# A change to a kernel

A Trainium2 kernel in raw Bass. Each change is traced through the code before it is run; then its result is given, and at the end why.

## The inputs

From the reference program:

~~~python
kernel_name = 'mk_xattn_ffn_d1_seqx_r8_73a04c'
~~~

The reference program's inputs, by name, type and shape:

~~~text
x: float32 [4, 256, 256]
ctx_2048: float32 [4, 64, 256]
L0_ffn_w_gate: float32 [1024, 256]
L0_ffn_w_up: float32 [1024, 256]
L0_ffn_w_down: float32 [256, 1024]
L0_ffn_ln_weight: float32 [1024]
~~~

## The kernel

This version passes the check below. Parts that the changes do not touch are left out, as marked.

~~~python
from contextlib import ExitStack
import concourse.bass as bass
from concourse import mybir
ALU = mybir.AluOpType
ACT = mybir.ActivationFunctionType
AX = mybir.AxisListType
F32 = mybir.dt.float32
BF16 = mybir.dt.bfloat16
U32 = mybir.dt.uint32
P = 128
HEADS = 16
LN_EPS = 1e-5
RMS_EPS = 1e-6
QUANT_EPS = 1e-5
QMAX = 127.0
MASKED = -10000.0
MAGIC = 1.5 * 2.0**23
def xattn_bitnet_ffn(nc: bass.Bass, x: bass.AP, ctx_kv: bass.AP, w_gate: bass.AP, w_up: bass.AP,
                     w_down: bass.AP, ln_w: bass.AP, out: bass.AP):
    B, S, D = x.shape
    SK = ctx_kv.shape[1]
    I = w_gate.shape[0]
    HD = D // HEADS
    SCALE = float(HD) ** -0.5
    T = B * S // P
    PAIRS = B // 2
    NLN = T - PAIRS
    HH = D // P
    HPH = HEADS // HH
    G = P // 32
    C = I // P
    HV = HD + 1
    assert (B, S, SK, D, T, HH, G, C) == (4, 256, 64, 256, 8, 2, 4, 8) and SK * HH == P
# ... lines 34 to 42 stand in the diff
        def sem(name):
            return stack.enter_context(nc.semaphore(name))
# ... lines 45 to 51 stand in the diff
        lnw = sb("lnw", [P, I])
        absum = sb("absum", [P, 6])
        wmean = sb("wmean", [P, 3])
        wscale = sb("wscale", [P, 3])
# ... lines 56 to 75 stand in the diff
        mv = sb("mv", [P, T + PAIRS, 2])
        vpe = sb("vpe", [P, T + PAIRS])
        rstd = sb("rstd", [P, T + PAIRS])
        half = sb("half", [P, T])
        mhalf = sb("mhalf", [P, T + PAIRS])
        amax = sb("amax", [P, T])
        inv_s = sb("inv_s", [P, T])
        s_x = sb("s_x", [P, T])
        cn = sb("cn", [P, T])
        cgu = sb("cgu", [P, 2, T])
        n_x = sb("n_x", [P, T, D], BF16)
        n_xt = sb("n_xt", [P, T, HH, P], BF16)
        sg = sb("sg", [P, 2, I])
        us = sb("us", [P, 3, I])
        hw = sb("hw", [P, 3, I])
        hr = sb("hr", [P, 2, I])
        n_h = sb("n_h", [P, 2, I], BF16)
        n_ht = sb("n_ht", [P, 2, C, P], BF16)
        sumsq = sb("sumsq", [P, T])
        msq = sb("msq", [P, T])
        hmax = sb("hmax", [P, T])
        floor_h = sb("floor_h", [P, T])
        den2 = sb("den2", [P, T, 2])
        rec2 = sb("rec2", [P, T, 2])
        cd = sb("cd", [P, T])
        wide = [stack.enter_context(nc.psum_tensor(f"wide{i}", [P, 2 * 512], F32)) for i in range(2)]
        gate_ps, up_ps = wide
        score_ps = [wide[i // 2][:, 512 * (i % 2):512 * (i % 2) + 512] for i in range(G)]
        ring = [stack.enter_context(nc.psum_tensor(f"ring{i}", [P, 512], F32)) for i in range(2)]
        acc_ps = [stack.enter_context(nc.psum_tensor(f"acc{i}", [P, 512], F32)) for i in range(2)]
        s_ctx = sem("s_ctx")
        s_xq = sem("s_xq")
        s_xf = sem("s_xf")
        s_xp = sem("s_xp")
        s_w = [sem(f"s_w{k}") for k in range(6)]
        s_lnw = sem("s_lnw")
        s_out = sem("s_out")
        const0 = sem("const0")
        const_pe = sem("const_pe")
        const_head = sem("const_head")
        const_pow = sem("const_pow")
        const_par = sem("const_par")
        const_mask = sem("const_mask")
        vbd_ready = sem("vbd_ready")
        vbar_ps = sem("vbar_ps")
        vbar_ready = sem("vbar_ready")
        y_ready = sem("y_ready")
        yq_ready = sem("yq_ready")
        st_ready = sem("st_ready")
        mv_ready = sem("mv_ready")
        vpe_ready = sem("vpe_ready")
        rstd_ready = sem("rstd_ready")
        xc_ready = sem("xc_ready")
# ... lines 129 to 148 stand in the diff
        nxt_ready = sem("nxt_ready")
        g_ps = sem("g_ps")
        u_ps = sem("u_ps")
        silu_ready = sem("silu_ready")
        us_ready = sem("us_ready")
        hw_ready = sem("hw_ready")
        hmax_ready = sem("hmax_ready")
        sq_ready = sem("sq_ready")
        rms_step = sem("rms_step")
        rms_ready = sem("rms_ready")
        rec_ready = sem("rec_ready")
        hr_ready = sem("hr_ready")
        nh_ready = sem("nh_ready")
        nht_ready = sem("nht_ready")
        down_ps = sem("down_ps")
        cd_ready = sem("cd_ready")
        o_ready = sem("o_ready")
        def filled(eng, name):
# ... lines 167 to 181 stand in the diff
                    src = (w_gate, w_up)[m].rearrange("(c p) h -> p c h", p=P)[:, C // 2 * k:C // 2 * (k + 1), :]
                    dst = wraw[m][:, n * k:n * (k + 1)].rearrange("p (c h) -> p c h", h=D)
                else:
                    src = w_down[P * k:P * (k + 1), :]
                    dst = wraw[m][:, n * k:n * (k + 1)]
# ... lines 187 to 201 stand in the diff
                if t < B:
                    sp.dma_start(out[t, 0:P, :], xs[:, t, :]).then_inc(s_out, 16)
                    n_out += 1
                else:
                    row, pr = (128, t - 4) if t < NLN else (192, t - 6)
                    for q in range(2):
                        sp.dma_start(out[2 * pr + q, row:row + 64, :], xs[64 * q:64 * q + 64, t, :]).then_inc(s_out, 16)
                        n_out += 1
            sp.wait_ge(s_out, 16 * n_out)
        @block.gpsimd
        def _(pool):
            steps = [0]
            def link(ins):
# ... lines 215 to 225 stand in the diff
            link(pool.memset(headsel[:, :], SCALE))
            link(pool.affine_select(out=headsel[:, :], in_=headsel[:, :], compare_op=ALU.is_ge, fill=0.0, base=0,
                                    pattern=[[-HD, HPH]], channel_multiplier=1))
            pool.affine_select(out=headsel[:, :], in_=headsel[:, :], compare_op=ALU.is_ge, fill=0.0, base=HD - 1,
                               pattern=[[HD, HPH]], channel_multiplier=-1).then_inc(const_head, 1)
            pool.memset(mhalf[:, :], -0.5).then_inc(const_pow, 1)
            pool.memset(half[:, :], 0.5).then_inc(const_pow, 1)
            pool.wait_ge(const_pow, 2)
            def rows_rstd(n, i0, k):
                pool.wait_ge(mv_ready, i0 + k if i0 >= PAIRS else k)
                pool.tensor_scalar(vpe[:, i0:i0 + k], mv[:, i0:i0 + k, 1], 1.0, LN_EPS,
                                   ALU.mult, ALU.add).then_inc(vpe_ready, 1)
                pool.wait_ge(vpe_ready, n + 1)
                pool.tensor_tensor(rstd[:, i0:i0 + k], vpe[:, i0:i0 + k], mhalf[:, i0:i0 + k],
                                   ALU.pow).then_inc(rstd_ready, 1)
            pool.memset(mval[:, :], MASKED).then_inc(const_mask, 1)
            link(pool.memset(masked[:, :], 1.0))
            link(pool.affine_select(out=masked[0:64, :], in_=masked[0:64, :], compare_op=ALU.is_gt, fill=0.0,
                                    base=0, pattern=[[1, SK]], channel_multiplier=-1))
            pool.affine_select(out=masked[64:P, :], in_=masked[64:P, :], compare_op=ALU.is_gt, fill=0.0,
                               base=0, pattern=[[1, SK]], channel_multiplier=-1).then_inc(const_mask, 1)
            pool.wait_ge(const_mask, 2)
            rows_rstd(0, 0, PAIRS)
# ... lines 249 to 326 stand in the diff
                if 2 * m + k >= 2:
# ... lines 328 to 391 stand in the diff
            def link(ins):
                steps[0] += 1
                ins.then_inc(chain, 1)
                dve.wait_ge(chain, steps[0])
            stats = [0]
            def row_stats(i, rows):
                dve.bn_stats(st6[:, i, :], rows).then_inc(st_ready, 1)
                stats[0] += 1
                dve.wait_ge(st_ready, stats[0])
                dve.bn_aggr(mv[:, i, :], st6[:, i, :]).then_inc(mv_ready, 1)
# ... lines 402 to 405 left out
            dve.tensor_reduce(parity[:, :], headsel[:, :].rearrange("p (i r) -> p r i", r=2), AX.X,
                              ALU.add).then_inc(const_par, 1)
            dve.wait_ge(rstd_ready, 1)
            dve.wait_ge(mv_ready, PAIRS)
            for pr in range(PAIRS):
# ... lines 411 to 444 stand in the diff
                                      ALU.subtract).then_inc(xc_ready, 1)
                dve.wait_ge(xc_ready, a + n)
                link(dve.tensor_reduce(amax[:, a:a + n], xc[:, a:a + n, :], AX.X, ALU.max, apply_absolute_value=True))
            def row_scales(g):
                a, n = GROUPS[g]
                r = slice(a, a + n)
                rs = rstd[:, PAIRS + a:PAIRS + a + n]
                dve.wait_ge(rstd_ready, g + 2)
# ... lines 453 to 459 stand in the diff
            def row_factors(g):
                a, n = GROUPS[g]
                r = slice(a, a + n)
                dve.wait_ge(wsc_ready, 4)
                for m in (GATE, UP):
                    dve.tensor_scalar(cgu[:, m, r], inv_s[:, r], wmean[:, m:m + 1], None,
                                      ALU.mult).then_inc(cgu_ready, 1)
            def rows_t(t):
# ... lines 468 to 475 stand in the diff
                link(dve.reciprocal(rden[:, pr, :], pv[:, :, HD]))
                dve.tensor_tensor(att[:, pr, :].rearrange("p (h v) -> p h v", v=HD), pv[:, :, 0:HD],
                                  rden[:, pr, :].rearrange("p (h a) -> p h a", a=1).broadcast_to([P, HEADS, HD]),
                                  ALU.mult).then_inc(yq_ready, 1)
# ... lines 480 to 532 stand in the diff
                    if k >= 3:
                        dve.wait_ge(sq_ready, k - 2)
# ... lines 535 to 559 stand in the diff
        def _(pe):
# ... lines 561 to 576 stand in the diff
            for pr in range(PAIRS):
                for h in range(HH):
# ... lines 579 to 597 stand in the diff
                pe.wait_ge(abs_ready, 2 * m + 2)
                for k in range(2):
                    last = pe.matmul(dst[:, 0:1], fillN[:, :], absum[:, 2 * m + k:2 * m + k + 1],
                                     start=(k == 0), stop=(k == 1))
                last.then_inc(ring_full, 1)
# ... lines 603 to 623 stand in the diff
                pe.wait_ge(nx_ready, t + 1)
                for h in range(HH):
                    last = pe.transpose(dst[:, P * h:P * (h + 1)], n_x[:, t, P * h:P * (h + 1)], identb[:, :])
# ... lines 627 to 694 stand in the diff
    import numpy as _np
    import concourse.bacc as _bacc
    from concourse import mybir as _mybir
# ... lines 698 to 704 left out
    for i, (shape, dtype) in enumerate(_OUTS):
# ... lines 706 to 711 left out
~~~

## The check

Each version is built for the chip and then run in the instruction-level simulator with its race detector on. The run must end, and the outputs must be finite and agree with the reference within bounds. A version can fail by a data race, a semaphore race, a deadlock, NaN or inf, wrong values, a read of memory that it has not written, or a refusal by the build. The simulator fills memory that was never written with NaN and refuses most reads of bytes that still belong to an earlier tile.

## Change 1, to the kernel above

~~~diff
--- before.py
+++ after.py
@@ -34,9 +34,9 @@
     WN = C * D
     INV_N = 1.0 / (I * D)
     GATE, UP, DOWN = range(3)
-    FILLS = ["kT", "qT", "mean0", "p0", "w00", "w01", "p1", "p2", "mean1", "p3", "w10", "w11",
-             "x0", "x1", "x2", "x3", "x4", "x5", "mean2", "w20", "w21", "x6", "x7"]
-    FILLS += [f"h{t}" for t in range(T)]
+    FILLS = ["kT", "qT", "mean0", "p0", "w00", "w01", "mean1", "p1", "p2", "w10", "w11", "p3",
+             "x0", "x1", "x2", "x3", "mean2", "x4", "x5", "w20", "w21", "h0", "h1", "x6", "x7"]
+    FILLS += [f"h{t}" for t in range(2, T)]
     with ExitStack() as stack:
         def sb(name, shape, dt=F32):
             return stack.enter_context(nc.sbuf_tensor(name, shape, dt))
@@ -45,7 +45,7 @@
         xs = sb("xs", [P, T, D])
         ys = sb("ys", [P, T, D])
         xc = sb("xc", [P, T, D])
-        ctxs = sb("ctxs", [P, B, P])
+        ctxs = sb("ctxs", [P, B, D])
         wraw = [sb(f"wraw{m}", [P, WN]) for m in range(3)]
         wtern = [sb(f"wtern{m}", [P, WN], BF16) for m in range(3)]
         w_t = [sb(f"w_t{m}", [P, HH, I] if m < DOWN else [P, C, D], BF16) for m in range(3)]
@@ -56,20 +56,20 @@
         junk = sb("junk", [P, 2, I])
         ident = sb("ident", [P, P])
         identb = sb("identb", [P, P], BF16)
-        avg = sb("avg", [P, HH, P])
+        avg = sb("avg", [P, P])
         fillN = sb("fillN", [P, P])
         headsel = sb("headsel", [P, HPH])
         parity = sb("parity", [P, 2])
         masked = sb("masked", [P, SK])
         mval = sb("mval", [P, 1])
-        k_t = sb("k_t", [P, B, P])
+        k_bd = sb("k_bd", [P, B * HH, 2, SK])
         qn = sb("qn", [P, PAIRS, D])
-        q_bd = sb("q_bd", [P, PAIRS * HH * 2, 2, SK])
+        q_t = sb("q_t", [P, PAIRS, HH, P])
         vbar = sb("vbar", [P, B, D])
-        v_bd = sb("v_bd", [P, B, HEADS, HV])
+        v_bd = sb("v_bd", [P, B, HEADS // 2, 2, HV])
         negmax = sb("negmax", [P, G, 2 * B])
-        probs = sb("probs", [P, G, 2 * B, SK])
-        p_t = sb("p_t", [P, G, B, P])
+        probs = sb("probs", [P, G, PAIRS * HH, 2 * SK])
+        p_t = sb("p_t", [P, G, PAIRS * HH, P])
         rden = sb("rden", [P, PAIRS, HEADS])
         att = sb("att", [P, PAIRS, D])
         st6 = sb("st6", [P, T + PAIRS, 6])
@@ -129,20 +129,20 @@
         chain = sem("chain")
         qn_ready = sem("qn_ready")
         ring_full = sem("ring_full")
-        ring_free = [sem(f"ring_free{i}") for i in range(2)]
-        kt_ready = sem("kt_ready")
-        qbd_ready = sem("qbd_ready")
+        kbd_ready = sem("kbd_ready")
+        qt_ready = sem("qt_ready")
         score_ready = sem("score_ready")
+        negmax_ready = sem("negmax_ready")
         centred = sem("centred")
         exp_ready = sem("exp_ready")
         pt_ready = sem("pt_ready")
         pv_ready = sem("pv_ready")
-        pv_free = sem("pv_free")
         abs_ready = sem("abs_ready")
         wsc_ready = sem("wsc_ready")
         wr_ready = sem("wr_ready")
         wt_ready = sem("wt_ready")
         wT_ready = sem("wT_ready")
+        cn_ready = sem("cn_ready")
         xr_ready = sem("xr_ready")
         cgu_ready = sem("cgu_ready")
         nx_ready = sem("nx_ready")
@@ -167,15 +167,23 @@
             eng.wait_ge(ring_full, FILLS.index(name) + 1)
         def bank(name):
             return ring[FILLS.index(name) % 2]
-        def freed(name):
-            return ring_free[FILLS.index(name) % 2]
+        READ = {"kT": (kbd_ready, 2), "qT": (qt_ready, 1)}
+        for m in range(3):
+            READ[f"mean{m}"] = (wsc_ready, 2 * m + 1)
+            for k in range(2):
+                READ[f"w{m}{k}"] = (wT_ready, 2 * m + k + 1)
+        for i in range(G):
+            READ[f"p{i}"] = (pt_ready, i + 1)
+        for t in range(T):
+            READ[f"x{t}"] = (nxt_ready, t + 1)
+            READ[f"h{t}"] = (nht_ready, t + 1)
         GROUPS = [(0, 4), (4, 2), (6, 2)]
         block = stack.enter_context(nc.Block())
         @block.sync
         def _(sp):
-            for h in range(HH):
-                sp.dma_start(ctxs[SK * h:SK * (h + 1), :, :],
-                             ctx_kv[:, :, P * h:P * (h + 1)].rearrange("b k d -> k b d")).then_inc(s_ctx, 16)
+            for par in range(2):
+                sp.dma_start(ctxs[SK * par:SK * (par + 1), :, :], ctx_kv.rearrange("b k d -> k b d")).then_inc(s_ctx, 16)
+            sp.dma_start(xs[:, 0:B, :], x[:, 0:P, :].rearrange("b p d -> p b d")).then_inc(s_xf, 16)
             def load_weight(m, k):
                 n = WN // 2
                 if m < DOWN:
@@ -187,15 +195,14 @@
                 sp.dma_start(dst, src).then_inc(s_w[2 * m + k], 16)
             load_weight(GATE, 0)
             load_weight(GATE, 1)
-            sp.dma_start(xs[:, 0:B, :], x[:, 0:P, :].rearrange("b p d -> p b d")).then_inc(s_xf, 16)
+            load_weight(UP, 0)
+            load_weight(UP, 1)
             for q in range(2):
                 sp.dma_start(xs[64 * q:64 * q + 64, 4:6, :],
                              x[q::2, 128:192, :].rearrange("r q d -> q r d")).then_inc(s_xp, 16)
-            load_weight(UP, 0)
-            load_weight(UP, 1)
+            sp.dma_start(lnw[:, :], ln_w.partition_broadcast(P)).then_inc(s_lnw, 16)
             load_weight(DOWN, 0)
             load_weight(DOWN, 1)
-            sp.dma_start(lnw[:, :], ln_w.partition_broadcast(P)).then_inc(s_lnw, 16)
             n_out = 0
             for t in range(T):
                 sp.wait_ge(o_ready, t + 1)
@@ -215,11 +222,7 @@
                 steps[0] += 1
                 ins.then_inc(const0, 1)
                 pool.wait_ge(const0, steps[0])
-            link(pool.memset(avg[:, :, :], 1.0 / SK))
-            link(pool.affine_select(out=avg[:, :, :], in_=avg[:, :, :], compare_op=ALU.is_ge, fill=0.0, base=0,
-                                    pattern=[[-SK, HH], [0, P]], channel_multiplier=1))
-            pool.affine_select(out=avg[:, :, :], in_=avg[:, :, :], compare_op=ALU.is_ge, fill=0.0, base=SK - 1,
-                               pattern=[[SK, HH], [0, P]], channel_multiplier=-1).then_inc(const_pe, 1)
+            pool.memset(avg[:, :], 0.5 / SK).then_inc(const_pe, 1)
             link(pool.memset(ident[:, :], 0.0))
             pool.affine_select(out=ident[:, :], in_=ident[:, :], compare_op=ALU.not_equal, fill=1.0, base=0,
                                pattern=[[-1, P]], channel_multiplier=1).then_inc(const_pe, 1)
@@ -249,78 +252,94 @@
             pool.memset(fillN[:, :], INV_N).then_inc(const_pe, 1)
             pool.wait_ge(const_pe, 2)
             pool.tensor_copy(identb[:, :], ident[:, :]).then_inc(const_pe, 1)
-            link(pool.memset(v_bd[:, :, :, :], 0.0))
-            pool.wait_ge(s_ctx, 16 * HH)
-            for h in range(HH):
-                rows, hs = slice(SK * h, SK * (h + 1)), slice(HPH * h, HPH * (h + 1))
-                pool.memset(v_bd[rows, :, hs, HD:HV], 1.0).then_inc(vbd_ready, 1)
+            pool.wait_ge(s_ctx, 32)
+            link(pool.memset(v_bd[:, :, :, :, :], 0.0))
+            for par in range(2):
+                rows = slice(SK * par, SK * (par + 1))
+                pool.memset(v_bd[rows, :, :, par, HD:HV], 1.0).then_inc(vbd_ready, 1)
                 for b in range(B):
-                    pool.tensor_copy(v_bd[rows, b, hs, 0:HD],
-                                     ctxs[rows, b, :].rearrange("p (h d) -> p h d", d=HD)).then_inc(vbd_ready, 1)
-                pool.wait_ge(vbd_ready, (B + 1) * (h + 1))
-            pool.wait_ge(vbar_ready, HH)
-            pool.wait_ge(s_xf, 16)
-            for b in range(B):
-                pool.tensor_tensor(ys[:, b, :], xs[:, b, :], vbar[:, b, :], ALU.add).then_inc(y_ready, 1)
-            pool.wait_ge(s_xp, 32)
-            for q in range(2):
-                r = slice(64 * q, 64 * q + 64)
-                for pr in range(PAIRS):
-                    pool.tensor_tensor(ys[r, 4 + pr, :], xs[r, 4 + pr, :], vbar[r, 2 * pr + q, :],
-                                       ALU.add).then_inc(y_ready, 1)
-                pool.wait_ge(y_ready, B + 2 * q + 2)
-            rows_rstd(1, PAIRS, 4)
-            rows_rstd(2, PAIRS + 4, 2)
+                    pool.tensor_copy(v_bd[rows, b, :, par, 0:HD],
+                                     ctxs[rows, b, :].rearrange("p (h r d) -> p h r d", r=2, d=HD)[:, :, par, :]
+                                     ).then_inc(vbd_ready, 1)
+                pool.wait_ge(vbd_ready, (B + 1) * (par + 1))
+            def add_mean(t):
+                pool.tensor_tensor(ys[:, t, :], xs[:, t, :], vbar[:, t, :], ALU.add).then_inc(y_ready, 1)
+            def add_mean_pairs():
+                pool.wait_ge(s_xp, 32)
+                for q in range(2):
+                    r = slice(64 * q, 64 * q + 64)
+                    for pr in range(PAIRS):
+                        pool.tensor_tensor(ys[r, 4 + pr, :], xs[r, 4 + pr, :], vbar[r, 2 * pr + q, :],
+                                           ALU.add).then_inc(y_ready, 1)
+                    pool.wait_ge(y_ready, B + 2 * q + 2)
+            def scale_rows(t):
+                pool.wait_ge(cn_ready, [i for i, (a, n) in enumerate(GROUPS) if a <= t][-1] + 1)
+                pool.tensor_scalar(xc[:, t, :], xc[:, t, :], cn[:, t:t + 1], MAGIC,
+                                   ALU.mult, ALU.add).then_inc(xr_ready, 1)
             def round_rows(t):
                 pool.wait_ge(xr_ready, t + 1)
                 pool.tensor_scalar(n_x[:, t, :], xc[:, t, :], 1.0, -MAGIC, ALU.mult, ALU.add).then_inc(nx_ready, 1)
-            for t in range(NLN):
+            def round_weight(m, k):
+                n = WN // 2
+                pool.wait_ge(wr_ready, 2 * m + k + 1)
+                pool.tensor_scalar(wtern[m][:, n * k:n * (k + 1)], wraw[m][:, n * k:n * (k + 1)], -MAGIC, 1.0,
+                                   ALU.add, ALU.min).then_inc(wt_ready, 1)
+            pool.wait_ge(vbar_ready, HH)
+            pool.wait_ge(s_xf, 16)
+            for t in range(B):
+                add_mean(t)
+            rows_rstd(1, PAIRS, 4)
+            round_weight(GATE, 0)
+            round_weight(GATE, 1)
+            for t in range(B):
                 round_rows(t)
-            rows_rstd(3, PAIRS + 6, 2)
-            for t in range(NLN, T):
+            round_weight(UP, 0)
+            round_weight(UP, 1)
+            add_mean_pairs()
+            rows_rstd(2, PAIRS + 4, 2)
+            for t in range(B, NLN):
+                scale_rows(t)
+            for t in range(B, NLN):
                 round_rows(t)
+            round_weight(DOWN, 0)
+            round_weight(DOWN, 1)
             pool.wait_ge(s_lnw, 16)
-            for k in range(T + 2):
-                if k < T:
-                    pool.wait_ge(us_ready, k + 1)
-                    if k >= 3:
-                        pool.wait_ge(hr_ready, k - 2)
-                    pool.tensor_tensor(hw[:, k % 3, :], us[:, k % 3, :], lnw[:, :], ALU.mult).then_inc(hw_ready, 1)
-                if 1 <= k <= T:
-                    t = k - 1
-                    pool.wait_ge(sq_ready, t + 1)
-                    pool.tensor_scalar(msq[:, t:t + 1], sumsq[:, t:t + 1], 1.0 / I, RMS_EPS,
-                                       ALU.mult, ALU.add).then_inc(rms_step, 1)
-                    pool.wait_ge(rms_step, t + 1)
-                    pool.tensor_tensor(den2[:, t, 1:2], msq[:, t:t + 1], half[:, 0:1], ALU.pow).then_inc(rms_ready, 1)
-                    pool.wait_ge(rms_ready, 2 * t + 1)
-                    pool.tensor_scalar(floor_h[:, t:t + 1], den2[:, t, 1:2], QUANT_EPS / QMAX, 0.0,
-                                       ALU.mult, ALU.add).then_inc(rms_ready, 1)
-                if k >= 2:
-                    t = k - 2
-                    pool.wait_ge(hr_ready, t + 1)
-                    if t >= 2:
-                        pool.wait_ge(ring_full, FILLS.index(f"h{t - 2}") + 1)
-                    pool.tensor_scalar(n_h[:, t % 2, :], hr[:, t % 2, :], 1.0, -MAGIC,
-                                       ALU.mult, ALU.add).then_inc(nh_ready, 1)
+            for k in range(T):
+                pool.wait_ge(us_ready, k + 1)
+                if k >= 3:
+                    pool.wait_ge(hr_ready, k - 2)
+                pool.tensor_tensor(hw[:, k % 3, :], us[:, k % 3, :], lnw[:, :], ALU.mult).then_inc(hw_ready, 1)
+                pool.wait_ge(sq_ready, k + 1)
+                pool.tensor_scalar(msq[:, k:k + 1], sumsq[:, k:k + 1], 1.0 / I, RMS_EPS,
+                                   ALU.mult, ALU.add).then_inc(rms_step, 1)
+                pool.wait_ge(rms_step, k + 1)
+                pool.tensor_tensor(den2[:, k, 1:2], msq[:, k:k + 1], half[:, 0:1], ALU.pow).then_inc(rms_ready, 1)
+                pool.wait_ge(rms_ready, 2 * k + 1)
+                pool.tensor_scalar(floor_h[:, k:k + 1], den2[:, k, 1:2], QUANT_EPS / QMAX, 0.0,
+                                   ALU.mult, ALU.add).then_inc(rms_ready, 1)
+                if k == 3:
+                    rows_rstd(3, PAIRS + 6, 2)
+                    for t in range(NLN, T):
+                        scale_rows(t)
+                    for t in range(NLN, T):
+                        round_rows(t)
         @block.scalar
         def _(act):
             for q in range(2):
                 act.dma_start(xs[64 * q:64 * q + 64, 6:8, :],
                               x[q::2, 192:256, :].rearrange("r q d -> q r d")).then_inc(s_xq, 16)
-            for h in range(HH):
+            for h in range(2):
                 act.wait_ge(vbar_ps, h + 1)
-                act.activation(vbar[:, :, P * h:P * (h + 1)], score_ps[2 + h].rearrange("p (b d) -> p b d", b=B),
+                act.activation(vbar[:, 2 * h:2 * h + 2, :], score_ps[2 + h].rearrange("p (b d) -> p b d", b=2),
                                ACT.Copy).then_inc(vbar_ready, 1)
+            act.wait_ge(const_par, 1)
             filled(act, "kT")
-            act.activation(k_t[:, :, :], bank("kT")[:, :].rearrange("p (b k) -> p b k", b=B),
-                           ACT.Copy).then_inc(kt_ready, 1)
-            act.wait_ge(kt_ready, 1)
-            act.wait_ge(const_par, 1)
+            for par in range(2):
+                act.activation(k_bd[:, :, par, :], bank("kT")[:, :].rearrange("p (g k) -> p g k", k=SK),
+                               ACT.Copy, scale=parity[:, par:par + 1]).then_inc(kbd_ready, 1)
             filled(act, "qT")
-            for par in range(2):
-                ins = act.activation(q_bd[:, :, par, :], bank("qT")[:, :].rearrange("p (g q) -> p g q", q=SK),
-                                     ACT.Copy, scale=parity[:, par:par + 1]).then_inc(qbd_ready, 1)
+            act.activation(q_t[:, :, :, :].rearrange("p r h q -> p (r h q)"), bank("qT")[:, :],
+                           ACT.Copy).then_inc(qt_ready, 1)
             def abs_sum(m, k):
                 n = WN // 2
                 act.wait_ge(s_w[2 * m + k], 16)
@@ -328,64 +347,72 @@
                     act.wait_ge(abs_ready, 2 * m + k - 1)
                 act.activation(junk[:, k, 0:n], wraw[m][:, n * k:n * (k + 1)], ACT.Abs,
                                accum_out=absum[:, 2 * m + k:2 * m + k + 1]).then_inc(abs_ready, 1)
-            def scale_weight(m):
+            def scale_weight(m, k):
+                n = WN // 2
                 act.wait_ge(wsc_ready, 2 * m + 2)
-                act.activation(wraw[m][:, :], wraw[m][:, :], ACT.Copy, bias=MAGIC,
+                act.activation(wraw[m][:, n * k:n * (k + 1)], wraw[m][:, n * k:n * (k + 1)], ACT.Copy, bias=MAGIC,
                                scale=wscale[:, m:m + 1]).then_inc(wr_ready, 1)
             def exp(i):
                 act.wait_ge(centred, i + 1)
-                act.activation(probs[:, i, :, :], probs[:, i, :, :], ACT.Exp).then_inc(exp_ready, 1)
+                act.activation(probs[:, i, :, :].rearrange("p g k -> p (g k)"), score_ps[i],
+                               ACT.Exp).then_inc(exp_ready, 1)
             def p_out(i):
                 filled(act, f"p{i}")
-                act.activation(p_t[:, i, :, :], bank(f"p{i}")[:, :].rearrange("p (b q) -> p b q", b=B),
+                act.activation(p_t[:, i, :, :].rearrange("p g q -> p (g q)"), bank(f"p{i}")[:, :],
                                ACT.Copy).then_inc(pt_ready, 1)
-                freed_ = freed(f"p{i}")
-                act.wait_ge(pt_ready, i + 1)
-                act.sem_inc(freed_, 1)
-            act.wait_ge(qbd_ready, 2)
-            act.sem_inc(freed("kT"), 1)
-            act.sem_inc(freed("qT"), 1)
             abs_sum(GATE, 0)
             abs_sum(GATE, 1)
+            scale_weight(GATE, 0)
+            scale_weight(GATE, 1)
             exp(0)
-            scale_weight(GATE)
+            abs_sum(UP, 0)
+            exp(1)
             p_out(0)
-            exp(1)
+            abs_sum(UP, 1)
             exp(2)
             p_out(1)
-            abs_sum(UP, 0)
+            scale_weight(UP, 0)
+            scale_weight(UP, 1)
             exp(3)
             p_out(2)
-            abs_sum(UP, 1)
-            scale_weight(UP)
             p_out(3)
             abs_sum(DOWN, 0)
             abs_sum(DOWN, 1)
-            scale_weight(DOWN)
-            for k in range(T + 2):
+            scale_weight(DOWN, 0)
+            scale_weight(DOWN, 1)
+            def silu(k):
+                act.wait_ge(g_ps, k + 1)
+                act.wait_ge(cgu_ready, 2 * [i for i, (a, n) in enumerate(GROUPS) if a <= k][-1] + 2)
+                if k >= 2:
+                    act.wait_ge(us_ready, k - 1)
+                act.activation(sg[:, k % 2, :], gate_ps[:, :], ACT.Silu,
+                               scale=cgu[:, 0, k:k + 1]).then_inc(silu_ready, 1)
+            silu(0)
+            for k in range(T + 3):
+                if k + 1 < T:
+                    silu(k + 1)
                 if k < T:
-                    act.wait_ge(g_ps, k + 1)
-                    act.wait_ge(cgu_ready, 2 * [i for i, (a, n) in enumerate(GROUPS) if a <= k][-1] + 2)
+                    act.wait_ge(us_ready, k + 1)
+                    act.wait_ge(abs_ready, 6)
                     if k >= 2:
-                        act.wait_ge(us_ready, k - 1)
-                    act.activation(sg[:, k % 2, :], gate_ps[:, :], ACT.Silu,
-                                   scale=cgu[:, 0, k:k + 1]).then_inc(silu_ready, 1)
-                if k >= 2:
-                    t = k - 2
+                        act.wait_ge(sq_ready, k - 1)
+                    act.activation(junk[:, k % 2, :], us[:, k % 3, :], ACT.Square,
+                                   accum_out=sumsq[:, k:k + 1]).then_inc(sq_ready, 1)
+                if k >= 3:
+                    t = k - 3
+                    filled(act, f"h{t}")
+                    if t >= 2:
+                        act.wait_ge(down_ps, t - 1)
+                    act.activation(n_ht[:, t % 2, :, :].rearrange("p c q -> p (c q)"),
+                                   bank(f"h{t}")[:, :].bitcast(BF16), ACT.Copy).then_inc(nht_ready, 1)
+                if 1 <= k <= T:
+                    t = k - 1
                     act.wait_ge(rec_ready, t + 1)
                     act.wait_ge(hw_ready, t + 1)
                     if t >= 2:
                         act.wait_ge(nh_ready, t - 1)
                     act.activation(hr[:, t % 2, :], hw[:, t % 3, :], ACT.Copy, bias=MAGIC,
                                    scale=rec2[:, t, 0:1]).then_inc(hr_ready, 1)
-                if 1 <= k <= T:
-                    t = k - 1
-                    act.wait_ge(us_ready, t + 1)
-                    act.wait_ge(abs_ready, 6)
-                    if t >= 2:
-                        act.wait_ge(sq_ready, t - 1)
-                    act.activation(junk[:, t % 2, :], us[:, t % 3, :], ACT.Square,
-                                   accum_out=sumsq[:, t:t + 1]).then_inc(sq_ready, 1)
         @block.vector
         def _(dve):
             steps = [0]
@@ -411,34 +438,28 @@
                 dve.tensor_scalar(qn[:, pr, :], xs[:, 6 + pr, :], mv[:, pr, 0:1], rstd[:, pr:pr + 1],
                                   ALU.subtract, ALU.mult).then_inc(qn_ready, 1)
             def soften(i):
+                shape = [P, 2 * B, SK]
                 s3 = score_ps[i].rearrange("p (g k) -> p g k", k=SK)
-                shape = [P, 2 * B, SK]
                 dve.wait_ge(score_ready, i + 1)
                 dve.wait_ge(const_mask, 2)
                 link(dve.copy_predicated(s3, masked[:, :].bitcast(U32).rearrange("p (a k) -> p a k", a=1).broadcast_to(shape),
                                          mval[:, :].rearrange("p (a b) -> p a b", a=1).broadcast_to(shape)))
-                link(dve.tensor_reduce(negmax[:, i, :], s3, AX.X, ALU.max, negate=True))
-                dve.tensor_tensor(probs[:, i, :, :], s3,
-                                  negmax[:, i, :].rearrange("p (g a) -> p g a", a=1).broadcast_to(shape),
-                                  ALU.add).then_inc(centred, 1)
+                dve.tensor_reduce(negmax[:, i, :], s3, AX.X, ALU.max, negate=True).then_inc(negmax_ready, 1)
             def weight_scale(m):
                 filled(dve, f"mean{m}")
                 dve.tensor_scalar(wmean[:, m:m + 1], bank(f"mean{m}")[:, 0:1], QUANT_EPS, None,
                                   ALU.max).then_inc(wsc_ready, 1)
                 dve.wait_ge(wsc_ready, 2 * m + 1)
                 dve.reciprocal(wscale[:, m:m + 1], wmean[:, m:m + 1]).then_inc(wsc_ready, 1)
-                dve.sem_inc(freed(f"mean{m}"), 1)
-            def round_weight(m):
-                dve.wait_ge(wr_ready, m + 1)
-                dve.tensor_scalar(wtern[m][:, :], wraw[m][:, :], MAGIC, 1.0, ALU.subtract,
-                                  ALU.min).then_inc(wt_ready, 1)
             def weight_t(m, k):
                 filled(dve, f"w{m}{k}")
-                n = I
-                dst = w_t[m][:, k, :] if m < DOWN else w_t[m][:, C // 2 * k:C // 2 * (k + 1), :].rearrange("p c h -> p (c h)")
-                dve.tensor_scalar(dst, bank(f"w{m}{k}")[:, :].bitcast(BF16), -1.0, None, ALU.max).then_inc(wT_ready, 1)
-                dve.wait_ge(wT_ready, 2 * m + k + 1)
-                dve.sem_inc(freed(f"w{m}{k}"), 1)
+                src = bank(f"w{m}{k}")[:, :].bitcast(BF16)
+                if m < DOWN:
+                    dst = w_t[m][:, :, I // 2 * k:I // 2 * (k + 1)]
+                    src = src.rearrange("p (h i) -> p h i", h=HH)
+                else:
+                    dst = w_t[m][:, C // 2 * k:C // 2 * (k + 1), :].rearrange("p c h -> p (c h)")
+                dve.tensor_scalar(dst, src, -1.0, None, ALU.max).then_inc(wT_ready, 1)
             def centre_rows(a, n):
                 for t in range(a, a + n):
                     dve.tensor_scalar(xc[:, t, :], ys[:, t, :], mv[:, PAIRS + t, 0:1], None,
@@ -453,7 +474,10 @@
                 link(dve.tensor_tensor(inv_s[:, r], amax[:, r], rs, ALU.mult))
                 link(dve.tensor_scalar(inv_s[:, r], inv_s[:, r], QUANT_EPS, 1.0 / QMAX, ALU.max, ALU.mult))
                 link(dve.reciprocal(s_x[:, r], inv_s[:, r]))
-                link(dve.tensor_tensor(cn[:, r], s_x[:, r], rs, ALU.mult))
+                dve.tensor_tensor(cn[:, r], s_x[:, r], rs, ALU.mult).then_inc(cn_ready, 1)
+                if g > 0:
+                    return
+                dve.wait_ge(cn_ready, 1)
                 for t in range(a, a + n):
                     dve.tensor_scalar(xc[:, t, :], xc[:, t, :], cn[:, t:t + 1], MAGIC, ALU.mult,
                                       ALU.add).then_inc(xr_ready, 1)
@@ -468,8 +492,6 @@
                 filled(dve, f"x{t}")
                 dve.tensor_copy(n_xt[:, t, :, :].rearrange("p h q -> p (h q)"),
                                 bank(f"x{t}")[:, 0:P].bitcast(BF16)).then_inc(nxt_ready, 1)
-                dve.wait_ge(nxt_ready, t + 1)
-                dve.sem_inc(freed(f"x{t}"), 1)
             def attend(pr):
                 dve.wait_ge(pv_ready, pr + 1)
                 pv = acc_ps[pr][:, 0:HEADS * HV].rearrange("p (h v) -> p h v", v=HV)
@@ -480,53 +502,36 @@
                 dve.wait_ge(yq_ready, 2 * pr + 1)
                 dve.tensor_tensor(ys[:, 6 + pr, :], xs[:, 6 + pr, :], att[:, pr, :], ALU.add).then_inc(yq_ready, 1)
                 dve.wait_ge(yq_ready, 2 * pr + 2)
+            def tile_stats(t):
+                if t < NLN:
+                    dve.wait_ge(y_ready, t + 1 if t < B else t + 3)
+                row_stats(PAIRS + t, ys[:, t, :])
+            for t in range(4):
+                tile_stats(t)
+            weight_scale(GATE)
             soften(0)
-            weight_scale(GATE)
+            dve.wait_ge(mv_ready, PAIRS + 4)
+            centre_rows(0, 4)
+            row_scales(0)
             soften(1)
-            round_weight(GATE)
-            soften(2)
             weight_t(GATE, 0)
             weight_t(GATE, 1)
+            weight_scale(UP)
+            row_factors(0)
+            soften(2)
             soften(3)
-            for t in range(NLN):
-                dve.wait_ge(y_ready, t + 1 if t < B else t + 3)
-                row_stats(PAIRS + t, ys[:, t, :])
-                if t == 3:
-                    dve.wait_ge(mv_ready, PAIRS + 4)
-                    centre_rows(0, 4)
-                    row_scales(0)
-            weight_scale(UP)
-            round_weight(UP)
-            row_factors(0)
+            weight_t(UP, 0)
+            weight_t(UP, 1)
+            for t in range(4):
+                rows_t(t)
+            weight_scale(DOWN)
+            for t in range(4, NLN):
+                tile_stats(t)
             dve.wait_ge(mv_ready, PAIRS + 6)
             centre_rows(4, 2)
             row_scales(1)
             row_factors(1)
-            weight_t(UP, 0)
-            weight_t(UP, 1)
-            for t in range(NLN):
-                rows_t(t)
-            weight_scale(DOWN)
-            for pr in range(PAIRS):
-                attend(pr)
-                row_stats(PAIRS + 6 + pr, ys[:, 6 + pr, :])
-            dve.wait_ge(mv_ready, PAIRS + 8)
-            centre_rows(6, 2)
-            row_scales(2)
-            row_factors(2)
-            round_weight(DOWN)
-            weight_t(DOWN, 0)
-            weight_t(DOWN, 1)
-            for t in range(NLN, T):
-                rows_t(t)
             for k in range(T + 4):
-                if 2 <= k < T + 2:
-                    t = k - 2
-                    dve.wait_ge(rms_ready, 2 * t + 2)
-                    dve.wait_ge(hmax_ready, t + 1)
-                    link(dve.scalar_tensor_tensor(den2[:, t, 0:1], hmax[:, t:t + 1], 1.0 / QMAX,
-                                                  floor_h[:, t:t + 1], ALU.mult, ALU.max))
-                    dve.reciprocal(rec2[:, t, :], den2[:, t, :]).then_inc(rec_ready, 1)
                 if k < T:
                     dve.wait_ge(u_ps, k + 1)
                     dve.wait_ge(silu_ready, k + 1)
@@ -535,25 +540,46 @@
                         dve.wait_ge(hw_ready, k - 2)
                     dve.scalar_tensor_tensor(us[:, k % 3, :], up_ps[:, :], cgu[:, 1, k:k + 1], sg[:, k % 2, :],
                                              ALU.mult, ALU.mult).then_inc(us_ready, 1)
+                if k == 0:
+                    rows_t(4)
+                    rows_t(5)
+                    weight_t(DOWN, 0)
+                    weight_t(DOWN, 1)
+                if k in (1, 2):
+                    attend(k - 1)
+                    row_stats(PAIRS + 5 + k, ys[:, 5 + k, :])
+                if k == 2:
+                    dve.wait_ge(mv_ready, PAIRS + 8)
+                    centre_rows(6, 2)
+                if k == 4:
+                    rows_t(6)
+                    rows_t(7)
                 if 1 <= k <= T:
                     t = k - 1
                     dve.wait_ge(hw_ready, t + 1)
                     dve.tensor_reduce(hmax[:, t:t + 1], hw[:, t % 3, :], AX.X, ALU.max,
                                       apply_absolute_value=True).then_inc(hmax_ready, 1)
-                if 3 <= k < T + 3:
-                    t = k - 3
-                    filled(dve, f"h{t}")
+                    dve.wait_ge(rms_ready, 2 * t + 2)
+                    dve.wait_ge(hmax_ready, t + 1)
+                    link(dve.scalar_tensor_tensor(den2[:, t, 0:1], hmax[:, t:t + 1], 1.0 / QMAX,
+                                                  floor_h[:, t:t + 1], ALU.mult, ALU.max))
+                    dve.reciprocal(rec2[:, t, :], den2[:, t, :]).then_inc(rec_ready, 1)
+                if 2 <= k < T + 2:
+                    t = k - 2
+                    dve.wait_ge(hr_ready, t + 1)
                     if t >= 2:
-                        dve.wait_ge(down_ps, t - 1)
-                    dve.tensor_copy(n_ht[:, t % 2, :, :].rearrange("p c q -> p (c q)"),
-                                    bank(f"h{t}")[:, :].bitcast(BF16)).then_inc(nht_ready, 1)
-                    link(dve.scalar_tensor_tensor(cd[:, t:t + 1], den2[:, t, 0:1], wmean[:, DOWN:DOWN + 1],
-                                                  rec2[:, t, 1:2], ALU.mult, ALU.mult))
-                    dve.wait_ge(nht_ready, t + 1)
-                    dve.sem_inc(freed(f"h{t}"), 1)
+                        dve.wait_ge(ring_full, FILLS.index(f"h{t - 2}") + 1)
+                    dve.tensor_scalar(n_h[:, t % 2, :], hr[:, t % 2, :], MAGIC, None, ALU.subtract).then_inc(nh_ready, 1)
+                    dve.wait_ge(rec_ready, t + 1)
+                    dve.scalar_tensor_tensor(cd[:, t:t + 1], den2[:, t, 0:1], wmean[:, DOWN:DOWN + 1],
+                                             rec2[:, t, 1:2], ALU.mult, ALU.mult).then_inc(cd_ready, 1)
+                if k == 3:
+                    row_scales(2)
+                    row_factors(2)
                 if k >= 4:
                     t = k - 4
                     dve.wait_ge(down_ps, t + 1)
+                    dve.wait_ge(cd_ready, t + 1)
                     dve.scalar_tensor_tensor(xs[:, t, :], acc_ps[t % 2][:, 0:D], cd[:, t:t + 1], ys[:, t, :],
                                              ALU.mult, ALU.add).then_inc(o_ready, 1)
         @block.tensor
@@ -561,16 +587,19 @@
             def begin(name):
                 n = FILLS.index(name)
                 if n >= 2:
-                    pe.wait_ge(ring_free[n % 2], n // 2)
+                    pe.wait_ge(*READ[FILLS[n - 2]])
                 return ring[n % 2]
             pe.wait_ge(const_pe, 2)
-            pe.wait_ge(s_ctx, 16 * HH)
-            for h in range(HH):
-                pe.matmul(score_ps[2 + h], avg[:, h, :], ctxs[:, :, :].rearrange("p b d -> p (b d)"),
+            pe.wait_ge(s_ctx, 32)
+            for h in range(2):
+                pe.matmul(score_ps[2 + h], avg[:, :], ctxs[:, 2 * h:2 * h + 2, :].rearrange("p b d -> p (b d)"),
                           start=True, stop=True).then_inc(vbar_ps, 1)
             dst = begin("kT")
             for b in range(B):
-                last = pe.transpose(dst[:, P * b:P * (b + 1)], ctxs[:, b, :], ident[:, :])
+                for h in range(HH):
+                    g = HH * b + h
+                    last = pe.transpose(dst[:, SK * g:SK * (g + 1)], ctxs[0:SK, b, P * h:P * (h + 1)],
+                                        ident[0:SK, 0:SK])
             last.then_inc(ring_full, 1)
             dst = begin("qT")
             pe.wait_ge(qn_ready, PAIRS)
@@ -579,19 +608,23 @@
                     g = HH * pr + h
                     last = pe.transpose(dst[:, P * g:P * (g + 1)], qn[:, pr, P * h:P * (h + 1)], ident[:, :])
             last.then_inc(ring_full, 1)
-            pe.wait_ge(vbar_ready, HH)
-            pe.wait_ge(kt_ready, 1)
-            pe.wait_ge(qbd_ready, 2)
-            for i in range(G):
+            def scores(i):
                 r = slice(32 * i, 32 * i + 32)
-                for b in range(B):
+                for pr in range(PAIRS):
                     for h in range(HH):
-                        g = HH * 2 * (b // 2) + 2 * h + b % 2
-                        col = SK * (HH * b + h)
-                        last = pe.matmul(score_ps[i][:, col:col + SK],
-                                         q_bd[r, g, :, :].rearrange("p a q -> p (a q)"),
-                                         k_t[r, b, SK * h:SK * (h + 1)], start=True, stop=True)
+                        for q in range(2):
+                            g = HH * (2 * pr + q) + h
+                            col = 2 * SK * (HH * pr + h)
+                            last = pe.matmul(score_ps[i][64 * q:64 * q + 64, col:col + 2 * SK],
+                                             q_t[r, pr, h, 64 * q:64 * q + 64],
+                                             k_bd[r, g, :, :].rearrange("p a k -> p (a k)"),
+                                             start=(pr == 0 and h == 0), stop=True, skip_group_check=True)
                 last.then_inc(score_ready, 1)
+            def centre(i):
+                pe.wait_ge(negmax_ready, i + 1)
+                pe.matmul(score_ps[i], ident[:, :],
+                          negmax[:, i, :].rearrange("p (g a) -> p g a", a=1).broadcast_to([P, 2 * B, SK]),
+                          start=False, stop=True, skip_group_check=True).then_inc(centred, 1)
             def mean(m):
                 dst = begin(f"mean{m}")
                 pe.wait_ge(const_pe, 4)
@@ -603,21 +636,18 @@
             def p_fill(i):
                 dst = begin(f"p{i}")
                 pe.wait_ge(exp_ready, i + 1)
-                for b in range(B):
-                    last = pe.transpose(dst[:, P * b:P * (b + 1)],
-                                        probs[:, i, HH * b:HH * (b + 1), :].rearrange("p g k -> p (g k)"), ident[:, :])
+                for g in range(PAIRS * HH):
+                    last = pe.transpose(dst[:, P * g:P * (g + 1)], probs[:, i, g, :], ident[:, :])
                 last.then_inc(ring_full, 1)
             def w_fill(m, k):
                 dst = begin(f"w{m}{k}")[:, :].bitcast(BF16)
-                pe.wait_ge(wt_ready, m + 1)
-                pe.wait_ge(const_pe, 4)
+                pe.wait_ge(wt_ready, 2 * m + k + 1 if m < DOWN else 2 * m + 2)
                 for j in range(C):
                     if m < DOWN:
-                        src = wtern[m][:, D * j + P * k:D * j + P * (k + 1)]
+                        at = D * (C // 2 * k + j % 4) + P * (j // 4)
                     else:
-                        c = C // 2 * k + j // 2
-                        src = wtern[m][:, I * (j % 2) + P * c:I * (j % 2) + P * (c + 1)]
-                    last = pe.transpose(dst[:, P * j:P * (j + 1)], src, identb[:, :])
+                        at = I * (j % 2) + P * (C // 2 * k + j // 2)
+                    last = pe.transpose(dst[:, P * j:P * (j + 1)], wtern[m][:, at:at + P], identb[:, :])
                 last.then_inc(ring_full, 1)
             def x_fill(t):
                 dst = begin(f"x{t}")[:, 0:P].bitcast(BF16)
@@ -627,68 +657,89 @@
                 last.then_inc(ring_full, 1)
             def weigh(pr):
                 for i in range(G):
-                    for par in range(2):
+                    for h in range(HH):
                         for q in range(2):
-                            b = 2 * pr + q
-                            rhs = v_bd[:, b, :, :].rearrange("p (f g) v -> p f g v", f=HH)[:, :, 2 * i + par, :]
-                            dst = acc_ps[pr][64 * q:64 * q + 64, 0:HEADS * HV].rearrange(
-                                "p (f g v) -> p f g v", f=HH, v=HV)[:, :, 2 * i + par, :]
-                            last = pe.matmul(dst, p_t[:, i, b, SK * par:SK * (par + 1)], rhs, start=True, stop=True)
+                            j = G * h + i
+                            last = pe.matmul(acc_ps[pr][64 * q:64 * q + 64, 2 * HV * j:2 * HV * (j + 1)],
+                                             p_t[:, i, HH * pr + h, 64 * q:64 * q + 64],
+                                             v_bd[:, 2 * pr + q, j, :, :].rearrange("p r v -> p (r v)"),
+                                             start=True, stop=True)
                 last.then_inc(pv_ready, 1)
+            def project(m, t):
+                ps, done = ((gate_ps, g_ps), (up_ps, u_ps))[m]
+                pe.wait_ge(nxt_ready, t + 1)
+                if t == 0:
+                    pe.wait_ge(wT_ready, 2 * m + 2)
+                    pe.wait_ge(exp_ready, G)
+                else:
+                    pe.wait_ge(silu_ready if m == GATE else us_ready, t)
+                for h in range(HH):
+                    for j in range(2):
+                        last = pe.matmul(ps[:, 512 * j:512 * (j + 1)], n_xt[:, t, h, :],
+                                         w_t[m][:, h, 512 * j:512 * (j + 1)], start=(h == 0), stop=(h == HH - 1))
+                last.then_inc(done, 1)
+            pe.wait_ge(kbd_ready, 2)
+            pe.wait_ge(qt_ready, 1)
+            scores(0)
+            scores(1)
             mean(GATE)
+            pe.wait_ge(vbar_ready, 2)
+            scores(2)
+            centre(0)
+            scores(3)
+            centre(1)
             p_fill(0)
             w_fill(GATE, 0)
             w_fill(GATE, 1)
+            mean(UP)
+            centre(2)
             p_fill(1)
+            centre(3)
             p_fill(2)
-            mean(UP)
+            w_fill(UP, 0)
+            w_fill(UP, 1)
             p_fill(3)
+            for t in range(4):
+                x_fill(t)
             pe.wait_ge(pt_ready, G)
-            pe.wait_ge(vbd_ready, HH * (B + 1))
+            pe.wait_ge(vbd_ready, 2 * (B + 1))
             for pr in range(PAIRS):
                 weigh(pr)
-            w_fill(UP, 0)
-            w_fill(UP, 1)
-            for t in range(NLN):
+            project(GATE, 0)
+            project(UP, 0)
+            mean(DOWN)
+            project(GATE, 1)
+            for t in range(4, NLN):
                 x_fill(t)
-            mean(DOWN)
             w_fill(DOWN, 0)
             w_fill(DOWN, 1)
-            for t in range(NLN, T):
-                x_fill(t)
-            pe.wait_ge(centred, G)
             for k in range(T + 4):
-                if k < T:
-                    pe.wait_ge(nxt_ready, k + 1)
-                    for m, ps, done in ((GATE, gate_ps, g_ps), (UP, up_ps, u_ps)):
-                        if k == 0:
-                            pe.wait_ge(wT_ready, 2 * m + 2)
-                        else:
-                            pe.wait_ge(silu_ready if m == GATE else us_ready, k)
-                        for h in range(HH):
-                            for j in range(2):
-                                last = pe.matmul(ps[:, 512 * j:512 * (j + 1)], n_xt[:, k, h, :],
-                                                 w_t[m][:, h, 512 * j:512 * (j + 1)], start=(h == 0), stop=(h == HH - 1))
-                        last.then_inc(done, 1)
-                if k >= 4:
-                    t = k - 4
-                    if t == 0:
+                if k + 1 < T:
+                    project(UP, k + 1)
+                if k + 2 < T:
+                    project(GATE, k + 2)
+                if 3 <= k < T + 3:
+                    t = k - 3
+                    if t < 2:
                         pe.wait_ge(wT_ready, 6)
-                        pe.wait_ge(yq_ready, 2 * PAIRS)
-                    if t >= 2:
+                        pe.wait_ge(yq_ready, 2 * t + 2)
+                    else:
                         pe.wait_ge(o_ready, t - 1)
                     pe.wait_ge(nht_ready, t + 1)
                     for c in range(C):
                         last = pe.matmul(acc_ps[t % 2][:, 0:D], n_ht[:, t % 2, c, :], w_t[DOWN][:, c, :],
                                          start=(c == 0), stop=(c == C - 1))
                     last.then_inc(down_ps, 1)
-                if 3 <= k < T + 3:
-                    t = k - 3
+                if 2 <= k < T + 2:
+                    t = k - 2
                     dst = begin(f"h{t}")[:, :].bitcast(BF16)
                     pe.wait_ge(nh_ready, t + 1)
                     for c in range(C):
                         last = pe.transpose(dst[:, P * c:P * (c + 1)], n_h[:, t % 2, P * c:P * (c + 1)], identb[:, :])
                     last.then_inc(ring_full, 1)
+                if k == 3:
+                    x_fill(6)
+                    x_fill(7)
 _INS = ["x", "ctx_2048", "L0_ffn_w_gate", "L0_ffn_w_up", "L0_ffn_w_down", "L0_ffn_ln_weight"]
 _OUTS = [((4, 256, 256), "float32")]
 def kernel(**inputs):
~~~

### Trace

**Step 1. Hunks in order.**
- FILLS is reordered: mean1 before p1; h0 and h1 before x6 and x7.
- ctxs doubles in width. avg shrinks to [P, P]. k_t/q_bd become k_bd/q_t. v_bd and probs get new shapes.
- ring_free and pv_free go. kbd_ready, qt_ready, negmax_ready and cn_ready arrive. READ maps each fill to its reader's semaphore.
- DMA: ctx is loaded twice, and the loads are reordered.
- Pool: new v_bd fill, round_weight, scale_rows for tiles 4 to 7. n_h leaves.
- Act: two-batch vbar, k_bd, exp from PSUM, half scales, Silu one tile ahead, n_ht.
- DVE: soften stops at negmax. row_scales returns early for g > 0. n_h arrives, and the order is new.
- PE: scores, centre, weigh and project are rewritten.

**Step 2. Space.** ctxs +2048, avg −512, k_bd against k_t +2048, q_t against q_bd −2048: +1536 bytes. The large tensors total about 184 KB against roughly 208 KiB, so space is ample.

**Step 3. vbar.** Both ctxs halves hold all keys, so 128 rows × 0.5/64 gives the mean. `ctxs[:, 2 * h:2 * h + 2, :]` is 512 columns, one bank, and Act copies it to vbar batches 2h and 2h+1. s_ctx reaches 32 after both DMAs, and PE and Pool both wait for 32.

**Step 4. Score algebra.** kT column group g = 2b+h holds 64 keys: 8 × 64 = 512. k_bd[:, g, par] is scaled by parity, which carries SCALE on heads of that parity. For i=1, pr=1, h=0, q=1: g = 6, columns 256:384, output partitions 64:128, q_t[32:64, 1, 0, 64:128]. This is batch 3, the right heads. The last case is pr=1, h=1: columns 384:512. The mask depends on row modulo 64, as the rows require.

**Step 5. Do written bits survive until centre?** The q=0 start clears quadrants 0 and 1. The q=1 start clears quadrants 2 and 3. Later blocks have start=False onto clear bits, so they overwrite and set. The Trainium skill (PSUM) says the zero region is bank × written quadrants and VectorE writes leave bits alone. So after copy_predicated all 512 columns have set bits, and centre adds negmax to the masked data. Each score_ps[i] is its own bank, and different row tiles i target different banks, which avoids the row-tile collision.

**Step 6. Order around those banks.** Banks of scores 2 and 3 held vbar, and `pe.wait_ge(vbar_ready, 2)` precedes scores(2). DVE reads end before negmax_ready. exp waits centred i+1. project for t=0 waits exp_ready 4. The moving operand of centre is [P, 8, 64] with step 0 against a [P, 512] output: 512 elements each. Whether the builder objects to differing ranks is not shown; both are legal patterns for the engine.

**Step 7. weigh.** p_t rows are (par, key). j = 4h+i covers heads 2j and 2j+1, where v_bd[rows par, b, j, par] holds head 2j+par plus a one. Columns 34j reach 544? The slice is `2 * HV * j` with j up to 7: 34×7 = 238, end 272 = 16×17. This fits the bank and attend's view. The off-diagonal is zeroed by the linked memset.

**Step 8. Weights.** Half k of gate/up covers chunks 4k to 4k+3. j=5, k=1 reads D×5+128, meaning h=1, c=5, and lands at column 640 = h 1, offset 128, then in w_t[:, 1, 640:768]. Correct. Down needs both halves, so it waits wt_ready 2m+2 = 6. The removed const_pe 4 wait is covered by mean(GATE), earlier on the same queue. Pool computes (−MAGIC, then min 1) on SBUF.

**Step 9. Ring.** PE issue order is kT, qT, mean0, p0, w00, w01, mean1, p1, p2, w10, w11, p3, x0–x3, mean2, x4, x5, w20, w21, h0 (k=2), h1, x6, x7 (k=3), h2 (k=4). It equals FILLS. Each begin waits for the reader of entry n−2: mean0 on kbd 2, w01 on pt 1, h0 on wT 5, x7 on nht 2, h2 on nxt 7. Each counter has one engine advancing it in this order.

**Step 10. Deadlock in the opening?** DVE tile_stats need y 1–4, free of DVE once vbar exists. mean0 needs abs 2. Then soften(0), and row_scales(0) needs rstd 2, which Pool issues before round_weight. exp(0) needs centre(0), after scores(2). w01 needs p_out(0), which needs exp(0). Act reaches it after exp(1), whose centre(1) needs soften(1), issued before weight_t. mean1 needs wT 1 and abs 4: abs_sum(UP,1) follows p_out(0). centre(2) follows soften(2), after weight_scale(UP). p3 needs wT 3, after soften(3). mean2 waits nxt 3 and abs 6. No cycle.

**Step 11. Deadlock in the loop?** At k=0, x4 and x5 precede w20 and w21 on PE, and DVE reads them in that order after us 0. At k=3 DVE's row_scales(2) needs rstd 4. Pool needs us 4 and sq 4. us 3 is issued at DVE k=3's start. Act's silu(4) needs project(GATE,4) from PE k=2, then Square(3). Pool proceeds. x6 needs nx 7 and nht 1. x7 needs nht 2, from Act k=4 after Square(4), needing us 5, which DVE k=4 issues before rows_t(6). project(GATE,5) precedes down 0 and x6 on PE, so silu(5) is served. Closed. At k=5, down 2 needs o_ready 1 and nht 3, both available. The tail: Act's last k=10 handles h7; DVE k=11 outputs tile 7.

**Step 12. Slot reuse.**
- hw[k%3] waits hr_ready k−2. hr follows rec, hence hmax.
- us waits hw_ready and sq_ready k−2.
- sg waits us k−1.
- hr waits nh t−1; n_h waits ring_full of h(t−2).
- n_ht waits down_ps t−1.
- junk waits abs 6, then sq k−1.
- acc_ps[t] for t<2 waits yq 2t+2.

**Step 13. Shared counters and Pool.** xr_ready takes 1–4 from DVE. Pool adds 5 onward only after round_rows(3) waited 4, so no increment is confused. scale_rows waits cn_ready 2 or 3, after DVE's reads of xc. y_ready 7 and 8 match tiles 4 and 5. cd waits rec_ready, and output waits cd_ready. cgu counts 2, 4, 6 match silu. The Pool work moved here touches no PSUM.

**Step 14. Forecast.** No fault was followed to failure. The riskiest access is centre's accumulation onto DVE-masked scores. `start=(pr == 0 and h == 0)` with the negmax_ready wait closes it. Remaining doubt is the builder's view of centre's operand shapes. The forecast is a pass.

Verdict before the run: it passes the check (chance of passing: 85 in 100).

### Result

The version passed the check.

## Why change 1 passed

A near version deadlocked:

~~~text
DeadlockException: Deadlock detected!
simulate(): machine quiescent with 25 timeline(s) still parked — deadlock:
  core 0 I-1097: parked on SemWait { wait: SyncWait { sync_type: semaphore, id: 161, ant_name: Some("nht_ready"), wait_mode: sem_ge_imm, wait_value: Some(2), wait_reg: None }, receive_overhead_ns: 29 }
  core 0 I-238: parked on SemWait { wait: SyncWait { sync_type: semaphore, id: 155, ant_name: Some("sq_ready"), wait_mode: sem_ge_imm, wait_value: Some(6), wait_reg: None }, receive_overhead_ns: 35 }
[cut]
~~~

From that version to this one:

~~~diff
--- before.py
+++ after.py
@@ -36,6 +36,6 @@
     GATE, UP, DOWN = range(3)
     FILLS = ["kT", "qT", "mean0", "p0", "w00", "w01", "mean1", "p1", "p2", "w10", "w11", "p3",
-             "x0", "x1", "x2", "x3", "mean2", "x4", "x5", "w20", "w21", "h0", "x6", "x7"]
-    FILLS += [f"h{t}" for t in range(1, T)]
+             "x0", "x1", "x2", "x3", "mean2", "x4", "x5", "w20", "w21", "h0", "h1", "x6", "x7"]
+    FILLS += [f"h{t}" for t in range(2, T)]
     with ExitStack() as stack:
         def sb(name, shape, dt=F32):
@@ -738,8 +738,7 @@
                         last = pe.transpose(dst[:, P * c:P * (c + 1)], n_h[:, t % 2, P * c:P * (c + 1)], identb[:, :])
                     last.then_inc(ring_full, 1)
-                if k == 2:
+                if k == 3:
                     x_fill(6)
-                if k == 3:
-                    pass
+                    x_fill(7)
 _INS = ["x", "ctx_2048", "L0_ffn_w_gate", "L0_ffn_w_up", "L0_ffn_w_down", "L0_ffn_ln_weight"]
 _OUTS = [((4, 256, 256), "float32")]
~~~

The easiest place to break was the ring schedule around x6, x7 and the first h fills. `filled` waits for `FILLS.index(name) + 1`, and `begin` takes its bank and reader from the same index, so every name must be filled once, in list order. Here "h0", "h1", "x6", "x7" matches the PE: h0 at k=2, then h1, `x_fill(6)` and `x_fill(7)` at k=3. x7 waits `nht_ready` 2, which Act issues after h1 without needing x7.

The near version listed x7 before h1, but its loop had only `x_fill(6)` and `pass`; x7 was never filled. Its h1 was therefore the 24th increment of `ring_full`, while `filled(act, "h1")` waited for 25. The 25th could come only from h2, which stands on the PE queue behind the down matmul of t=1 and its `pe.wait_ge(nht_ready, t + 1)`, value 2. That is the message's nht_ready 2. Act, held at its k=4, had issued five Squares, so Pool at k=5 was parked on sq_ready 6. Both printed waits fit; that they belong to PE and Pool is read from the code, as the message names no engine. DVE's `filled` for x7 needed 24, which h1's increment met falsely.

The deciding rule is the kernel's own counting, from the code.

On a chip. No chip run of this version is shown, and a pass in the simulator leaves that open.

The trace in hindsight. The forecast was right. Step 9 decided it: it matched the PE order with FILLS through x7 and found x7 behind nht 2 and h2 behind nxt 7. Step 11 closed the cycle those waits might form, and recounts correctly. Step 6 left the builder's view of `centre`'s operand shapes as a guess, and step 14 kept it as the remaining doubt; the pass shows that the build and simulator accept it. Step 14 ranked that access as riskiest, while the near version broke in the ring order.

To carry over. When fills share one counter and a name list gives each wait value and bank, check that every listed name is filled exactly once and in list order, then follow the reader each moved fill waits for through the loop trip where it is issued.
